# A change to a kernel

A Trainium2 kernel in raw Bass. Each change is traced through the code before it is run; then its result is given, and at the end why.

## The inputs

From the reference program:

~~~python
kernel_name = 'mk_prb_d2_jaxref_r8_879a21'
~~~

The reference program's inputs, by name, type and shape:

~~~text
L0_attn_inputs: float32 [4, 512, 512]
L0_attn_conv_w: float32 [3, 512, 384]
L0_attn_conv_b: float32 [384]
L0_attn_wq: float32 [128, 16, 64]
L0_attn_bq: float32 [16, 64]
L0_attn_wk: float32 [128, 16, 64]
L0_attn_bk: float32 [16, 64]
L0_attn_wv: float32 [128, 16, 64]
L0_attn_bv: float32 [16, 64]
L0_attn_wo: float32 [16, 64, 128]
L0_attn_bo: float32 [128]
L0_attn_proj_w: float32 [128, 512]
L0_attn_proj_b: float32 [512]
L0_ffn_W_base: float32 [512, 512]
L0_ffn_b_base: float32 [512]
L0_ffn_W_router: float32 [8, 512]
L0_ffn_A_stack: float32 [8, 16, 512]
L0_ffn_B_stack: float32 [8, 512, 16]
L1_attn_wq: float32 [512, 512]
L1_attn_bq: float32 [512]
L1_attn_wk: float32 [512, 512]
L1_attn_bk: float32 [512]
L1_attn_wv: float32 [512, 512]
L1_attn_bv: float32 [512]
L1_attn_wl: float32 [512, 512]
L1_attn_bl: float32 [512]
L1_ffn_qweight_gu: uint32 [64, 2752]
L1_ffn_qzeros_gu: uint32 [4, 344]
L1_ffn_scales_gu: float32 [4, 2752]
L1_ffn_g_idx_gu: int32 [512]
L1_ffn_qweight_down: uint32 [172, 512]
L1_ffn_qzeros_down: uint32 [10, 64]
L1_ffn_scales_down: float32 [10, 512]
L1_ffn_g_idx_down: int32 [1376]
~~~

## The kernel

This version passes the check below. Parts that the changes do not touch are left out, as marked.

~~~python
from contextlib import ExitStack
import concourse.bass as bass
from concourse import mybir
F32 = mybir.dt.float32
F32R = mybir.dt.float32r
BF16 = mybir.dt.bfloat16
U32 = mybir.dt.uint32
I32 = mybir.dt.int32
ALU = mybir.AluOpType
ACT = mybir.ActivationFunctionType
AX_X = mybir.AxisListType.X
P = 128
NSEQ, L, D = 4, 512, 512
NT = L // P
KD = D // P
# ... lines 16 to 18 left out
HG = 4
# ... lines 20 to 22 left out
NE, RANK = 8, 16
# ... lines 24 to 37 left out
N_A = C_B + D
# ... lines 39 to 42 left out
N_BF = 36
# ... lines 44 to 60 left out
def layer0(nc, x, w0, bias_f, proj_b, base_b, ident, ident_bf, causal, iota8, x1_dram):
    with ExitStack() as ctx:
        def sb(name, shape, dt=F32):
            return ctx.enter_context(nc.sbuf_tensor(name, shape, dt))
        def sem(name):
            return ctx.enter_context(nc.semaphore(name))
        w_hi = sb("w0_hi", [P, N_A], F32R)
        w_lo = sb("w0_lo", [P, N_A], F32R)
        xin = sb("xin", [P, 2, D])
        xres = sb("xres", [P, 2, D])
        xT_hi = sb("xT_hi", [P, KD, L + 2], F32R)
        xT_lo = sb("xT_lo", [P, KD, L + 2], F32R)
# ... lines 73 to 86 left out
        bf = sb("bf", [P, N_BF])
        brow = sb("brow", [P, D])
        brow2 = sb("brow2", [P, D])
        idf = sb("idf", [P, P])
# ... lines 91 to 114 left out
        stage = qh[:].rearrange("p a b t -> p (a b t)").rearrange("p (s n) -> p s n", s=2)
        const_in, carrier = sem("const_in"), sem("carrier")
        w_in = [sem(f"w_in{s}") for s in range(2)]
        x_in = [sem(f"x_in{s}") for s in range(2)]
# ... lines 119 to 132 left out
        def carry(eng):
            eng.sem_inc(carrier, 1)
# ... lines 135 to 143 left out
        with nc.Block() as block:
# ... lines 145 to 226 left out
            def _(act):
# ... lines 228 to 248 left out
                def exps(i, s):
                    act.wait_ge(nmx_ready, STEPS * i + s + 1)
                    act.wait_ge(tr_full, STEPS * i + max(0, s - 2))
                    for h in range(HG):
                        e = act.activation(prob[:, s % 3, h * P:(h + 1) * P], ps[:, SC + s % 2, h * P:(h + 1) * P], ACT.Exp,
                                           bias=nmx[:, s % 3, h:h + 1], scale=DH0 ** -0.5, accum_out=sums[:, s % 3, h:h + 1])
                    e.then_inc(exp_done, 1)
# ... lines 256 to 295 left out
            def _(dve):
# ... lines 297 to 317 left out
                def kv(i, hg):
                    dve.wait_ge(av_done, STEPS * i + max(0, NBLK * (hg - 1)))
                    for hp in range(2):
                        u = use_act(hg, 2 + hp)
                        full(i, u)
                        dve.tensor_scalar(kh[DH0:P, hg % 2, hp, 1, :], ps[DH0:P, u % 2, :],
                                          bf[DH0:P, B_K + 2 * hg + hp:B_K + 2 * hg + hp + 1], None, ALU.add).then_inc(mm_dve, 1)
# ... lines 325 to 379 left out
                def o_los(i, hg):
                    for hp in range(2):
                        dve.wait_ge(o_hi_ready, 2 * NHG * i + 2 * hg + hp + 1)
                        dve.scalar_tensor_tensor(o_lo[:, hp, :], ps[:, AV + hp, :], bf[:, B_V + 2 * hg + hp:B_V + 2 * hg + hp + 1],
                                                 o_hi[:, hp, :].bitcast(F32), ALU.add, ALU.subtract).then_inc(o_lo_ready, 1)
                def body(i, last):
                    for m in range(3):
                        acted(i, m)
                        dve.scalar_tensor_tensor(c_lo[:, m, :], ps[:, m % 2, :], bf[:, B_CONV + m:B_CONV + m + 1],
                                                 c_hi[:, m, :].bitcast(F32), ALU.add, ALU.subtract).then_inc(mm_dve, 1)
# ... lines 390 to 406 left out
                    dve.tensor_tensor(hT_lo[:], ps[:, U_HT % 2, :], hT_hi[:].bitcast(F32), ALU.subtract).then_inc(mm_dve, 1)
                    dve.wait_ge(a_hi_ready, i + 1)
                    dve.scalar_tensor_tensor(a_lo[:], ps[:, WO, :], bf[:, B_O:B_O + 1], a_hi[:].bitcast(F32), ALU.add, ALU.subtract).then_inc(a_lo_ready, 1)
# ... lines 410 to 417 left out
                with dve.Fori(0, N_WCH // 2) as j:
                    for s in range(2):
                        dve.wait_ge(w_hi_ready, 2 * j + s + 1)
                        c = bass.ds((2 * j + s) * WCH, WCH)
                        dve.tensor_tensor(w_lo[:, c], stage[:, s, 0:WCH], w_hi[:, c].bitcast(F32), ALU.subtract).then_inc(w_lo_ready, 1)
                norm_pair(1, True)
                dve.wait_ge(const_in, 16 * 7)
# ... lines 425 to 431 left out
            def _(pe):
# ... lines 433 to 445 left out
                def qkv(i, hg):
# ... lines 447 to 459 left out
                def scores(i, s):
# ... lines 461 to 477 left out
                def weighted(i, s):
                    hg, b = s // NBLK, s % NBLK
                    pe.wait_ge(probT_ready, STEPS * i + s + 1)
                    if b == 0:
                        pe.wait_ge(mm_dve, (DVE_USES - NT) * i + freed("D", use_act(hg, 5) + 1))
                        pe.wait_ge(o_lo_ready, 2 * NHG * i + 2 * hg)
                    for h in range(HG):
                        r = DH0 * (h % 2)
                        last = pe.matmul(ps[r:r + DH0, AV + h // 2, b * P:(b + 1) * P], vh[:, hg % 2, b, h * DH0:(h + 1) * DH0],
                                         probT[:, s % 2, h * P:(h + 1) * P], start=True, stop=True, skip_group_check=True)
                    last.then_inc(av_done, 1)
# ... lines 489 to 496 left out
                def body(i, last_seq):
                    pe.wait_ge(xT_lo_ready, KD * i + KD)
# ... lines 499 to 531 left out
                    for t in range(NT):
                        u = U_X1 + t
                        take(i, u)
                        tok = slice(1 + t * P, 1 + (t + 1) * P)
                        ts = slice(t * P, (t + 1) * P)
                        for k in range(KD):
                            split3(pe, ps[:, u % 2, :], (xT_hi[:, k, tok], xT_lo[:, k, tok]), wt(C_BASE + k * D, D), k == 0, False)
# ... lines 539 to 547 left out
                pe.wait_ge(const_in, 16 * 7)
                pe.wait_ge(zeroed, 5)
                transposes_in(0)
                body(0, False)
                with pe.Fori(1, NSEQ - 1) as i:
# ... lines 553 to 560 stand in the diff
TPG = 4
NG = P // TPG
NCH = NT
# ... lines 564 to 566 left out
def attention1(nc, x1_dram, w1, bias_f, bv1, ident, q3, k3, v3, xT_dram, ctx_dram):
    with ExitStack() as ctx:
        def sb(name, shape, dt=F32):
            return ctx.enter_context(nc.sbuf_tensor(name, shape, dt))
        def sem(name):
            return ctx.enter_context(nc.semaphore(name))
        w_hi = sb("w1_hi", [P, N_B], F32R)
        w_lo = sb("w1_lo", [P, N_B], F32R)
        stage = sb("stage1", [P, 2, WCH1])
        xin = sb("xin1", [P, NT, D])
        xT_hi = sb("xT1_hi", [P, KD, L], F32R)
        xT_lo = sb("xT1_lo", [P, KD, L], F32R)
# ... lines 579 to 584 left out
        vb = sb("vb", [P, 2, NG, 2, TPG, 2, DH1], BF16)
        S = sb("S", [P, 2, NG, H1])
        T = sb("T", [P, NG * H1])
# ... lines 588 to 590 left out
        bf = sb("bf1", [P, N_BF])
        bvb = sb("bvb", [P, D])
        idf = sb("idf1", [P, P])
# ... lines 594 to 597 left out
        mv = sb("mv1", [P, NT, 2])
        veps = sb("veps1", [P, NT])
        rstd = sb("rstd1", [P, NT])
# ... lines 601 to 607 stand in the diff
        v_out = [sem(f"v_out{s}") for s in range(2)]
        xT_out = sem("xT_out")
        qk_in = [sem(f"qk_in{s}") for s in range(2)]
        v_in = [sem(f"v_in{s}") for s in range(2)]
        cx_out = [sem(f"cx_out{s}") for s in range(2)]
        names = ("w_hi_ready1 w_lo_ready1 zeroed1 mhalf_set1 st_done1 ve_ready1 rstd_ready1 xn_ready1 xt_done1 xT_hi_ready1 "
                 "xT_lo_ready1 mm_full1 hi_ready r_ready mid_ready lo_ready y_ready sc_full1 mx_ready1 sub_ready exp_ready "
                 "sum_ready rs_ready p_ready T_ready ph_ready T_rest pm_ready pl_ready av_done1 o_ready otr_full cx_ready")
        s_ = {n: sem(n) for n in names.split()}
# ... lines 617 to 644 stand in the diff
                        sp.dma_start(own[:, :, 0, :, :].rearrange("t g w d -> t g (w d)"), view[:, :, 0:2 * DH1]).then_inc(v_in[s], 16)
                        sp.dma_start(own[:, :, 1, 0, :], view[:, :, 2 * DH1:3 * DH1]).then_inc(v_in[s], 16)
                def store_ctx(a, c):
                    sp.wait_ge(s_["cx_ready"], 2 * NCH * a + 2 * c + 2)
                    for b in range(OB):
                        view = ctx_dram[bass.ds(a, 1), c * P + b * NG:c * P + (b + 1) * NG, :].rearrange("o t (h d) -> h (o t) d", d=DH1)
                        sp.dma_start(view, cx[32 * b:32 * b + 32, c % 2, :, :]).then_inc(cx_out[c % 2], 16)
                def store_qkv(i, u):
                    sp.wait_ge(s_["lo_ready"], NU * i + u + 1)
                    if u < 8:
                        dst = q3 if u < 4 else k3
                        view = dst[bass.ds(i, 1), :, (u % 4) * P:(u % 4 + 1) * P, :].rearrange("o w p t -> p (o w) t")
                        sp.dma_start(view, qk3[:, u % 2, :, :]).then_inc(qk_out[u % 2], 16)
                    else:
# ... lines 659 to 705 stand in the diff
                    v = S[:, c % 2, :, :]
                    pool.tensor_tensor(v, v, spread(rs[:], H1), ALU.mult).then_inc(s_["p_ready"], 1)
                def last_part(a, c):
                    pool.wait_ge(s_["pm_ready"], NCH * a + c + 1)
                    pool.tensor_tensor(pp[:, c % 2, 2, :], T[:], pp[:, c % 2, 1, :], ALU.subtract).then_inc(s_["pl_ready"], 1)
                def parts(i, u):
                    if u >= 8:
                        pool.wait_ge(s_["hi_ready"], NU * i + u + 1)
                        rv = rf[:, u % 2, :].rearrange("p (t d) -> p t d", d=DH1)
                        pool.tensor_tensor(rv, yf[:, u % 2, :].rearrange("p (t d) -> p t d", d=DH1), vp3[:, u % 2, :, 0, :], ALU.subtract).then_inc(s_["r_ready"], 1)
                    pool.wait_ge(s_["mid_ready"], NU * i + u + 1)
                    if u < 8:
                        pool.tensor_tensor(qk3[:, u % 2, 2, :], rf[:, u % 2, :], qk3[:, u % 2, 1, :], ALU.subtract).then_inc(s_["lo_ready"], 1)
# ... lines 719 to 746 stand in the diff
                        act.wait_ge(s_["mm_full1"], NU * i + u + 1)
                        act.wait_ge(qk_out[s], 64 * i + 16 * (u // 2))
                        act.activation(qk3[:, s, 0, :], ps[:, MM + s, :], ACT.Identity, bias=bf[:, B_Q1 + u:B_Q1 + u + 1]).then_inc(s_["hi_ready"], 1)
                    else:
                        act.wait_ge(s_["y_ready"], 4 * i + u - 8 + 1)
                        act.wait_ge(v_out[s], 32 * i + 16 * ((u - 8) // 2))
                        act.activation(vp3[:, s, :, 0, :], yf[:, s, :].rearrange("p (t d) -> p t d", d=DH1), ACT.Copy).then_inc(s_["hi_ready"], 1)
                def mid_part(i, u):
                    s = u % 2
                    act.wait_ge(s_["r_ready"], NU * i + u + 1)
                    if u < 8:
                        act.activation(qk3[:, s, 1, :], rf[:, s, :], ACT.Copy).then_inc(s_["mid_ready"], 1)
                    else:
                        act.activation(vp3[:, s, :, 1, :], rf[:, s, :].rearrange("p (t d) -> p t d", d=DH1), ACT.Copy).then_inc(s_["mid_ready"], 1)
                def exps(a, c):
# ... lines 762 to 771 stand in the diff
                    act.wait_ge(s_["av_done1"], NCH * a + c + 1)
                    act.wait_ge(s_["otr_full"], NCH * a + c)
# ... lines 774 to 817 stand in the diff
                        dve.bn_stats(stats[:, t, :], xin[:, t, :]).then_inc(s_["st_done1"], 1)
                    for t in range(NT):
                        dve.wait_ge(s_["st_done1"], 2 * NT * i + NT)
                        carry(dve)
                        dve.bn_aggr(mv[:, t, :], stats[:, t, :]).then_inc(s_["st_done1"], 1)
                    dve.wait_ge(s_["st_done1"], 2 * NT * i + 2 * NT)
                    dve.tensor_scalar(veps[:], mv[:, :, 1], EPS, None, ALU.add).then_inc(s_["ve_ready1"], 1)
# ... lines 825 to 830 stand in the diff
                def rest(i, u):
                    s = u % 2
                    dve.wait_ge(s_["lo_ready"], NU * i + max(0, u - 1))
                    if u < 8:
                        dve.wait_ge(s_["hi_ready"], NU * i + u + 1)
                        dve.scalar_tensor_tensor(rf[:, s, :], ps[:, MM + s, :], bf[:, B_Q1 + u:B_Q1 + u + 1], qk3[:, s, 0, :], ALU.add, ALU.subtract).then_inc(s_["r_ready"], 1)
                    else:
                        dve.wait_ge(s_["mm_full1"], NU * i + u + 1)
                        dve.tensor_tensor(yf[:, s, :], ps[:, MM + s, :], bvb[:], ALU.add).then_inc(s_["y_ready"], 1)
                def max_sub(a, c):
                    dve.wait_ge(s_["sc_full1"], NCH * a + c + 1)
                    for hf in range(2):
                        g = slice(hf * HB, (hf + 1) * HB)
                        v = ps[:, SC + hf, :].rearrange("p (g t) -> p g t", t=H1)
                        dve.tensor_reduce(mx[:, g], v, AX_X, ALU.max).then_inc(s_["mx_ready1"], 1)
                    for hf in range(2):
                        g = slice(hf * HB, (hf + 1) * HB)
                        v = ps[:, SC + hf, :].rearrange("p (g t) -> p g t", t=H1)
                        dve.wait_ge(s_["mx_ready1"], 2 * NCH * a + 2 * c + 2)
                        dve.tensor_tensor(S[:, c % 2, g, :], v, spread(mx[:, g], H1), ALU.subtract).then_inc(s_["sub_ready"], 1)
# ... lines 851 to 855 left out
                    dve.reciprocal(rs[:], sm[:]).then_inc(s_["rs_ready"], 1)
                def turn(a, c):
# ... lines 858 to 863 stand in the diff
                    dve.wait_ge(s_["otr_full"], NCH * a + c + 1)
                    dve.wait_ge(cx_out[c % 2], 16 * OB * (2 * a + c // 2))
# ... lines 866 to 896 stand in the diff
                    pe.wait_ge(s_["xn_ready1"], NT * i + NT)
                    for k in range(KD):
                        if k < 2:
                            pe.wait_ge(s_["y_ready"], 4 * i)
                        else:
                            pe.wait_ge(s_["xT_lo_ready1"], KD * i + k - 1)
                        for t in range(NT):
# ... lines 904 to 921 stand in the diff
                def scores(a, c):
                    s = c % 2
                    pe.wait_ge(qk_in[s], 16 * 12 * (2 * a + c // 2 + 1))
                    pe.wait_ge(s_["sub_ready"], 2 * NCH * a + 2 * c)
                    for g in range(NG):
                        for q in range(TPG):
                            t = TPG * g + q
                            col = (g % HB) * H1
                            last = pe.matmul(ps[32 * q:32 * q + 32, SC + g // HB, col:col + H1], qb[:, s, :, t], kb[:, s, :, t],
                                             start=True, stop=True, skip_group_check=True)
                    last.then_inc(s_["sc_full1"], 1)
                def weighted(a, c):
# ... lines 934 to 937 left out
                    for g in range(NG):
                        out = ps[:, OUT + g // HB, (g % HB) * H1:(g % HB + 1) * H1]
                        p3 = [pp[:, s, w, g * H1:(g + 1) * H1] for w in range(3)]
                        v_hm, v_l0 = (vb[:, s, g, n, :, :, :].rearrange("p q w d -> p (q w d)") for n in range(2))
# ... lines 942 to 944 left out
                    last.then_inc(s_["av_done1"], 1)
                def transposes_out(a, c):
                    pe.wait_ge(s_["o_ready"], 2 * NCH * a + 2 * c + 2)
                    pe.wait_ge(s_["cx_ready"], 2 * NCH * a + 2 * c)
# ... lines 949 to 982 stand in the diff
CC = 256
NPACK = 8
G_GU, G_D = D // P, INTER // P
def gu_chunks():
    return [(c, min(CC, INTER - c)) for c in range(0, INTER, CC)]
def dequant(nc, w, qw_gu, qz_gu, sc_gu, gi_gu, qw_d, qz_d, sc_d, gi_d):
    gu_hi, gu_lo, d_hi, d_lo = w
    tables = [("gu", c, n) for c, n in gu_chunks()] + [("d", 0, D)]
    units = [(n, k) for n, (kind, _, _) in enumerate(tables) for k in range(KD if kind == "gu" else FT)]
    with ExitStack() as ctx:
        def sb(name, shape, dt=F32):
            return ctx.enter_context(nc.sbuf_tensor(name, shape, dt))
        def sem(name):
            return ctx.enter_context(nc.semaphore(name))
        stage = sb("stage2", [P, 2, 512], U32)
        nib = sb("nib", [P, 2, 512], U32)
        wz = sb("wz", [P, 2, 512])
        wf = sb("wf", [P, 2, 512])
        shift = sb("shift", [P, 1], U32)
        part = sb("part", [G_D, 1])
# ... lines 1003 to 1041 left out
        with nc.Block() as block:
            @block.sync
            def _(sp):
                for kind, src, g, n in (("gu", gi_gu, G_GU, D), ("d", gi_d, G_D, INTER)):
                    sp.dma_start(gi[kind][:], bass.AP(src.tensor, 0, [[0, g], [1, n]])).then_inc(gi_in, 16)
# ... lines 1047 to 1055 left out
                for u, (n, k) in enumerate(units):
# ... lines 1057 to 1062 left out
                    for c, t, m in pieces(n):
                        src = bass.AP(qw.tensor, (k * P // NPACK) * cols + c, [[cols, rows(u) // NPACK], [0, NPACK], [1, m]])
                        sp.dma_start(stage[0:rows(u), u % 2, t:t + m], src).then_inc(q_in[u % 2], 16)
# ... lines 1066 to 1070 left out
            def _(pool):
                pool.iota(shift[:], [[0, 1]], base=0, channel_multiplier=4).then_inc(iota_done, 1)
                pool.iota(part[:], [[0, 1]], base=0, channel_multiplier=1, allow_small_or_imprecise_dtypes=True).then_inc(iota_done, 1)
                for u in range(len(units)):
# ... lines 1075 to 1077 left out
                    pool.tensor_tensor(lo, v, hi.bitcast(F32), ALU.subtract).then_inc(wq_lo_done, 1)
            @block.scalar
            def _(act):
                def table(n):
                    s, g = n % 2, groups(n)
                    act.wait_ge(tab_in[s], 16 * tab_loads(s, n + 1))
                    act.activation(s_hi[0:g, s, 0:width(n)], sraw[0:g, s, 0:width(n)], ACT.Copy).then_inc(s_hi_done, 1)
                table(0)
                for u, (n, k) in enumerate(units):
# ... lines 1087 to 1090 left out
                    act.activation(hi, wf[0:rows(u), u % 2, 0:2 * m].rearrange("p (s n) -> p s n", s=2), ACT.Copy).then_inc(wq_hi_done, 1)
            @block.vector
            def _(dve):
# ... lines 1094 to 1109 left out
                def table(n):
                    s, g, m = n % 2, groups(n), width(n)
                    dve.wait_ge(s_hi_done, n + 1)
                    dve.tensor_tensor(s_lo[0:g, s, 0:m], sraw[0:g, s, 0:m], s_hi[0:g, s, 0:m].bitcast(F32), ALU.subtract).then_inc(s_lo_done, 1)
# ... lines 1114 to 1118 left out
                def nibbles(u):
# ... lines 1120 to 1122 left out
                    dve.tensor_scalar(nib[0:r, u % 2, 0:m], stage[0:r, u % 2, 0:m], shift[0:r, :], 15, ALU.logical_shift_right, ALU.bitwise_and).then_inc(nib_done, 1)
# ... lines 1124 to 1126 left out
                for u, (n, k) in enumerate(units):
# ... lines 1128 to 1135 left out
                    dve.tensor_tensor(wz[0:r, u % 2, 0:m], nib[0:r, u % 2, 0:m], ps[0:r, b + 1, 0:m], ALU.subtract).then_inc(wz_done, 1)
# ... lines 1137 to 1155 left out
def feed_forward(nc, w, x1_dram, ctx_dram, xT_dram, out):
    gu_hi, gu_lo, d_hi, d_lo = w
    with ExitStack() as ctx:
        def sb(name, shape, dt=F32):
            return ctx.enter_context(nc.sbuf_tensor(name, shape, dt))
        def sem(name):
            return ctx.enter_context(nc.semaphore(name))
        xT_hi = sb("xT2_hi", [P, KD, L], F32R)
        xT_lo = sb("xT2_lo", [P, KD, L], F32R)
# ... lines 1165 to 1180 left out
        with nc.Block() as block:
            @block.sync
            def _(sp):
                def body(i):
                    sp.wait_ge(gu_full, FT * i)
                    for n, t in enumerate((xT_hi, xT_lo)):
                        sp.dma_start(t[:].rearrange("p k t -> p (k t)").bitcast(F32), xT_dram[bass.ds(i, 1), n, :, :].rearrange("o p n -> (o p) n")).then_inc(xT_in, 16)
                    sp.wait_ge(out_out, 64 * i)
                    for dst, src in ((xa, x1_dram), (xb, ctx_dram)):
                        sp.dma_start(dst[:], src[bass.ds(i * L, L), :].rearrange("(t p) d -> p t d", p=P)).then_inc(res_in, 16)
                    for t in range(NT):
                        sp.wait_ge(y_done, NT * i + t + 1)
                        sp.dma_start(out[bass.ds(i * L + t * P, P), :], xa[:, t, :]).then_inc(out_out, 16)
# ... lines 1194 to 1196 left out
                sp.wait_ge(out_out, 64 * NSEQ)
            @block.gpsimd
            def _(pool):
                def body(i):
                    pool.wait_ge(res_in, 32 * i + 32)
                    for t in range(NT):
                        pool.tensor_tensor(xa[:, t, :], xa[:, t, :], xb[:, t, :], ALU.add).then_inc(res_sum, 1)
                    for m in range(FT):
                        r = rows(m)
                        pool.wait_ge(h_hi_done, FT * i + m + 1)
                        pool.tensor_tensor(h_lo[0:r, m % 2, :], hf[0:r, m % 2, :], h_hi[0:r, m % 2, :].bitcast(F32), ALU.subtract).then_inc(h_lo_done, 1)
# ... lines 1208 to 1211 left out
            def _(act):
# ... lines 1213 to 1217 left out
                def body(i):
                    for m in range(FT):
                        r = rows(m)
                        gate_tanh(i, m)
                        act.wait_ge(hf_done, FT * i + m + 1)
                        act.wait_ge(down_done, FT * i + max(0, m - 1))
                        act.activation(h_hi[0:r, m % 2, :], hf[0:r, m % 2, :], ACT.Copy).then_inc(h_hi_done, 1)
# ... lines 1225 to 1271 left out
def block_kernel(nc, x, w0, bias_f, proj_b, base_b, w1, bv1, qw_gu, qz_gu, sc_gu, gi_gu, qw_d, qz_d, sc_d, gi_d,
# ... lines 1273 to 1275 left out
    x1_dram = scratch("x1_dram", [NSEQ * L, D])
    ctx_dram = scratch("ctx_dram", [NSEQ, L, D])
    xT_dram = scratch("xT_dram", [NSEQ, 2, P, KD * L])
# ... lines 1279 to 1282 left out
    attention1(nc, x1_dram, w1, bias_f, bv1, ident, q3, k3, v3, xT_dram, ctx_dram)
    with ExitStack() as ctx:
        w = [ctx.enter_context(nc.sbuf_tensor(n, s, F32R)) for n, s in
             (("gu_hi", [P, KD, 2 * INTER]), ("gu_lo", [P, KD, 2 * INTER]), ("d_hi", [P, FT, D]), ("d_lo", [P, FT, D]))]
        dequant(nc, w, qw_gu, qz_gu, sc_gu, gi_gu, qw_d, qz_d, sc_d, gi_d)
        feed_forward(nc, w, x1_dram, ctx_dram.rearrange("s t d -> (s t) d"), xT_dram, out)
def tiles(a):
    import numpy as np
    return np.ascontiguousarray(a.reshape(-1, P, a.shape[1]).transpose(1, 0, 2).reshape(P, -1))
def kernel(**inputs):
    import ml_dtypes
    import numpy as np
    import concourse.bacc as bacc
    from concourse.bass_utils import run_bass_kernel_spmd
    a = {k: np.asarray(v) for k, v in inputs.items()}
    w0 = np.concatenate([
        tiles(a["L0_attn_conv_w"].reshape(TAPS * D, 3 * W)),
        a["L0_attn_wq"].reshape(W, H0 * DH0), a["L0_attn_wk"].reshape(W, H0 * DH0), a["L0_attn_wv"].reshape(W, H0 * DH0),
        tiles(a["L0_attn_wo"].reshape(H0 * DH0, W)), a["L0_attn_proj_w"], tiles(a["L0_ffn_W_base"].T),
        tiles(np.concatenate([a["L0_ffn_A_stack"].reshape(ER, D).T, a["L0_ffn_W_router"].T, np.zeros((D, AR - ER - NE), np.float32)], 1)),
# ... lines 1303 to 1309 stand in the diff
        "proj_b": a["L0_attn_proj_b"], "base_b": a["L0_ffn_b_base"], "w1": w1, "bv1": a["L1_attn_bv"],
        "qw_gu": a["L1_ffn_qweight_gu"], "qz_gu": a["L1_ffn_qzeros_gu"], "sc_gu": a["L1_ffn_scales_gu"], "gi_gu": a["L1_ffn_g_idx_gu"],
        "qw_d": a["L1_ffn_qweight_down"], "qz_d": a["L1_ffn_qzeros_down"], "sc_d": a["L1_ffn_scales_down"], "gi_d": a["L1_ffn_g_idx_down"],
        "ident": np.eye(P, dtype=np.float32), "ident_bf": np.eye(P).astype(ml_dtypes.bfloat16),
        "causal": np.tile(above, (1, HG)), "iota8": np.tile(np.arange(NE, dtype=np.float32), (P, NT)),
    }
    arrays = {k: np.ascontiguousarray(v) for k, v in arrays.items()}
    nc = bacc.Bacc("TRN2", target_bir_lowering=False, num_devices=1)
    args = {k: nc.dram_tensor(k, v.shape, mybir.dt.from_np(v.dtype), kind="ExternalInput").ap() for k, v in arrays.items()}
    out = nc.dram_tensor("out", [NSEQ * L, D], F32, kind="ExternalOutput").ap()
    block_kernel(nc, **args, out=out)
    r = run_bass_kernel_spmd(nc, [arrays], core_ids=[0])
    return r.results[0]["out"].reshape(NSEQ, L, D)
~~~

## The check

Each version is built for the chip and then run in the instruction-level simulator with its race detector on. The run must end, and the outputs must be finite and agree with the reference within bounds. A version can fail by a data race, a semaphore race, a deadlock, NaN or inf, wrong values, a read of memory that it has not written, or a refusal by the build. The simulator fills memory that was never written with NaN and refuses most reads of bytes that still belong to an earlier tile. The race detector takes semaphore waits and drains, with what follows from them, as order. Queue order serves between TensorE's matmuls and transposes, except in the row-tile case below; on another engine it does not order a compute instruction's write after an earlier compute instruction's read, whatever the distance. It also counts as data races, when nothing orders them, two engines on one PSUM bank and 32-partition quadrant, reads included; two matmuls from different row tiles of one tiling mode into one bank and quadrant; and two Pool instructions in which different Q7 cores both read or both write the same 16 partitions, the cores being counted from each operand's start partition. A wait on an engine's compute instruction covers its earlier compute instructions. Most reads of SBUF or PSUM bytes last written under another tensor's name are refused, padding included.

## Change 1, to the kernel above

~~~diff
--- before.py
+++ after.py
@@ -553,8 +553,9 @@
                     body(i, False)
                 body(NSEQ - 1, True)
 N_B = KD * 3 * D
-WCH1 = 768
+WCH1 = 1024
 N_WCH1 = N_B // WCH1
+WCH1_Q = KD * D // WCH1
 QPARTS = (0, 0, 0, 1, 1, 2)
 KPARTS = (0, 1, 2, 0, 1, 0)
 KS = len(QPARTS) * DH1
@@ -601,7 +602,7 @@
         mhalf = sb("mhalf1", [P, NT])
         ps = ctx.enter_context(nc.psum_tensor("ps1", [P, 8, 512], F32))
         MM, SC, OUT, TR = 0, 2, 4, 6
-        const_in, carrier = sem("const1_in"), sem("carrier1")
+        const_in, ident_in, carrier = sem("const1_in"), sem("ident1_in"), sem("carrier1")
         w_in = [sem(f"w1_in{s}") for s in range(2)]
         x_in = sem("x1_in")
         qk_out = [sem(f"qk_out{s}") for s in range(2)]
@@ -617,28 +618,45 @@
         def carry(eng):
             eng.sem_inc(carrier, 1)
         NU = 12
+        def chunk(i, c, lag):
+            return (i - 1, c - lag) if c >= lag else (i - 2, c - lag + NCH)
+        def has(i, c, lag, att, carried):
+            return att if c >= lag else carried
+        def upto(n):
+            return max(0, n) if isinstance(n, int) else n
         with nc.Block() as block:
             @block.sync
             def _(sp):
-                sp.dma_start(bf[:], bias_f).then_inc(const_in, 16)
-                sp.dma_start(idf[:], ident).then_inc(const_in, 16)
-                sp.dma_start(bvb[:], bass.AP(bv1.tensor, 0, [[0, P], [1, D]])).then_inc(const_in, 16)
+                sp.dma_start(xin[:], x1_dram[0:L, :].rearrange("(t p) d -> p t d", p=P)).then_inc(x_in, 16)
+                sp.dma_start(idf[:], ident).then_inc(ident_in, 16)
                 for j in range(N_WCH1):
                     s = j % 2
                     if j >= 2:
                         sp.wait_ge(s_["w_hi_ready1"], j - 1)
                         sp.wait_ge(s_["w_lo_ready1"], j - 1)
                     sp.dma_start(stage[:, s, :], w1[:, j * WCH1:(j + 1) * WCH1]).then_inc(w_in[s], 16)
+                    if j == 1:
+                        sp.dma_start(bf[:], bias_f).then_inc(const_in, 16)
+                        sp.dma_start(bvb[:], bass.AP(bv1.tensor, 0, [[0, P], [1, D]])).then_inc(const_in, 16)
                 def load_qk(a, c):
                     s = c % 2
-                    sp.wait_ge(s_["sc_full1"], NCH * a + max(0, c - 1))
+                    if c == 0:
+                        for o in range(2):
+                            sp.wait_ge(qk_out[o], 64 * a + 64)
+                            carry(sp)
+                    sp.wait_ge(s_["sc_full1"], upto(NCH * a + c - 1))
                     for dst, src, parts in ((qb, q3, QPARTS), (kb, k3, KPARTS)):
                         for j, part in enumerate(parts):
                             view = src[bass.ds(a, 1), part, :, c * P:(c + 1) * P].rearrange("o (h d) t -> d (o h) t", d=DH1)
                             sp.dma_start(dst[DH1 * j:DH1 * (j + 1), s, :, :], view).then_inc(qk_in[s], 16)
                 def load_v(a, c):
                     s = c % 2
-                    sp.wait_ge(s_["av_done1"], NCH * a + max(0, c - 1))
+                    if c == 0:
+                        sp.wait_ge(s_["zeroed1"], 1)
+                        for o in range(2):
+                            sp.wait_ge(v_out[o], 32 * a + 32)
+                            carry(sp)
+                    sp.wait_ge(s_["av_done1"], upto(NCH * a + c - 1))
                     for q in range(TPG):
                         view = v3[bass.ds(a, 1), c * P:(c + 1) * P, :, :].rearrange("o (g q) t n -> (o q) t g n", q=TPG)[q]
                         own = vb[32 * q:32 * q + 32, s, :, :, q, :, :]
@@ -659,47 +677,39 @@
                         t = u - 8
                         view = v3[bass.ds(i, 1), t * P:(t + 1) * P, :, :].rearrange("o p t n -> (o p) t n")
                         sp.dma_start(view, vp3[:, u % 2, :, :, :].rearrange("p t w d -> p t (w d)")).then_inc(v_out[u % 2], 16)
-                def body(i, qkv, att):
+                def body(i, qkv, att, carried):
                     if qkv:
-                        sp.wait_ge(s_["xt_done1"], KD * i)
-                        sp.dma_start(xin[:], x1_dram[bass.ds(i * L, L), :].rearrange("(t p) d -> p t d", p=P)).then_inc(x_in, 16)
-                    if att:
-                        for s in range(2):
-                            sp.wait_ge(qk_out[s], 64 * i)
-                            carry(sp)
-                            sp.wait_ge(v_out[s], 32 * i)
-                        for c in range(2):
-                            load_qk(i - 1, c)
-                            load_v(i - 1, c)
-                    if qkv:
+                        if not (isinstance(i, int) and i == 0):
+                            sp.wait_ge(s_["xt_done1"], KD * i)
+                            sp.dma_start(xin[:], x1_dram[bass.ds(i * L, L), :].rearrange("(t p) d -> p t d", p=P)).then_inc(x_in, 16)
                         sp.wait_ge(s_["xT_lo_ready1"], KD * i + KD)
-                        sp.dma_start(xT_dram[bass.ds(i, 1), 0, :, :].rearrange("o p n -> (o p) n"), xT_hi[:].rearrange("p k t -> p (k t)").bitcast(F32)).then_inc(xT_out, 16)
-                        sp.dma_start(xT_dram[bass.ds(i, 1), 1, :, :].rearrange("o p n -> (o p) n"), xT_lo[:].rearrange("p k t -> p (k t)").bitcast(F32)).then_inc(xT_out, 16)
+                        for part, xT in ((0, xT_hi), (1, xT_lo)):
+                            view = xT_dram[bass.ds(i, 1), part, :, :].rearrange("o p n -> (o p) n")
+                            sp.dma_start(view, xT[:].rearrange("p k t -> p (k t)").bitcast(F32)).then_inc(xT_out, 16)
                     for c in range(NCH):
-                        if att and 1 <= c < NCH - 1:
+                        if att and c < NCH - 1:
                             load_qk(i - 1, c + 1)
+                        if qkv and c == NCH - 1:
+                            load_qk(i, 0)
+                        if has(i, c, 1, att, carried):
+                            load_v(*chunk(i, c, 1))
+                        if has(i, c, 3, att, carried):
+                            store_ctx(*chunk(i, c, 3))
                         if qkv:
                             for u in range(3 * c, 3 * c + 3):
                                 store_qkv(i, u)
-                        if att and 1 <= c < NCH - 1:
-                            load_v(i - 1, c + 1)
-                        if att and c >= 2:
-                            store_ctx(i - 1, c - 2)
-                    if att:
-                        store_ctx(i - 1, NCH - 2)
-                        store_ctx(i - 1, NCH - 1)
-                body(0, True, False)
-                body(1, True, True)
+                body(0, True, False, False)
+                body(1, True, True, False)
                 with sp.Fori(2, NSEQ) as i:
-                    body(i, True, True)
-                body(NSEQ, False, True)
+                    body(i, True, True, True)
+                body(NSEQ, False, True, True)
+                body(NSEQ + 1, False, False, True)
                 sp.wait_ge(xT_out, 32 * NSEQ)
                 for s in range(2):
                     sp.wait_ge(cx_out[s], 16 * OB * NCH // 2 * NSEQ)
             @block.gpsimd
             def _(pool):
                 pool.memset(mhalf[:], -0.5).then_inc(s_["mhalf_set1"], 1)
-                pool.memset(vb[:].rearrange("p s g n q w d -> p (s g n q w d)").bitcast(U32), 0).then_inc(s_["zeroed1"], 1)
                 pool.wait_ge(s_["mhalf_set1"], 1)
                 def normalise(a, c):
                     pool.wait_ge(s_["rs_ready"], NCH * a + c + 1)
@@ -719,28 +729,34 @@
                     else:
                         rv = rf[:, u % 2, :].rearrange("p (t d) -> p t d", d=DH1)
                         pool.tensor_tensor(vp3[:, u % 2, :, 2, :], rv, vp3[:, u % 2, :, 1, :], ALU.subtract).then_inc(s_["lo_ready"], 1)
-                def body(i, qkv, att):
+                def body(i, qkv, att, carried):
                     if qkv:
                         pool.wait_ge(s_["ve_ready1"], i + 1)
                         pool.tensor_tensor(rstd[:], veps[:], mhalf[:], ALU.pow).then_inc(s_["rstd_ready1"], 1)
+                        if isinstance(i, int) and i == 0:
+                            pool.memset(vb[:].rearrange("p s g n q w d -> p (s g n q w d)").bitcast(U32), 0).then_inc(s_["zeroed1"], 1)
                     for c in range(NCH):
                         if qkv:
-                            for u in range(3 * c, 3 * c + 3):
-                                parts(i, u)
+                            parts(i, 3 * c)
+                            parts(i, 3 * c + 1)
                         if att:
                             normalise(i - 1, c)
-                            last_part(i - 1, c)
-                body(0, True, False)
-                body(1, True, True)
+                        if has(i, c, 1, att, carried):
+                            last_part(*chunk(i, c, 1))
+                        if qkv:
+                            parts(i, 3 * c + 2)
+                body(0, True, False, False)
+                body(1, True, True, False)
                 with pool.Fori(2, NSEQ) as i:
-                    body(i, True, True)
-                body(NSEQ, False, True)
+                    body(i, True, True, True)
+                body(NSEQ, False, True, True)
+                body(NSEQ + 1, False, False, True)
             @block.scalar
             def _(act):
-                for j in range(N_WCH1):
-                    act.wait_ge(w_in[j % 2], 16 * (j // 2) + 16)
-                    act.activation(w_hi[:, j * WCH1:(j + 1) * WCH1], stage[:, j % 2, :], ACT.Copy).then_inc(s_["w_hi_ready1"], 1)
-                act.wait_ge(const_in, 48)
+                def w_his(steps):
+                    for j in steps:
+                        act.wait_ge(w_in[j % 2], 16 * (j // 2) + 16)
+                        act.activation(w_hi[:, j * WCH1:(j + 1) * WCH1], stage[:, j % 2, :], ACT.Copy).then_inc(s_["w_hi_ready1"], 1)
                 def first_part(i, u):
                     s = u % 2
                     if u < 8:
@@ -762,10 +778,11 @@
                     act.wait_ge(s_["sub_ready"], 2 * NCH * a + 2 * c + 2)
                     v = S[:, c % 2, :, :].rearrange("p g t -> p (g t)")
                     act.activation(v, v, ACT.Exp, scale=DH1 ** -0.5).then_inc(s_["exp_ready"], 1)
-                def prob_parts(a, c):
+                def prob_hi(a, c):
                     act.wait_ge(s_["T_ready"], NCH * a + c + 1)
-                    act.wait_ge(s_["av_done1"], NCH * a + max(0, c - 1))
+                    act.wait_ge(s_["av_done1"], upto(NCH * a + c - 1))
                     act.activation(pp[:, c % 2, 0, :], T[:], ACT.Copy).then_inc(s_["ph_ready"], 1)
+                def prob_mid(a, c):
                     act.wait_ge(s_["T_rest"], NCH * a + c + 1)
                     act.activation(pp[:, c % 2, 1, :], T[:], ACT.Copy).then_inc(s_["pm_ready"], 1)
                 def o_copy(a, c):
@@ -774,44 +791,55 @@
                     for hf in range(2):
                         act.activation(osb[:, :, 2 * hf:2 * hf + 2, :].rearrange("p a b h -> p b a h"),
                                        ps[:, OUT + hf, :].rearrange("p (b a h) -> p b a h", b=2, h=H1), ACT.Copy).then_inc(s_["o_ready"], 1)
-                def body(i, qkv, att):
-                    if att:
-                        exps(i - 1, 0)
+                def body(i, qkv, att, carried):
+                    if isinstance(i, int) and i == 0:
+                        w_his(range(WCH1_Q))
+                    if has(i, 0, 1, att, carried):
+                        prob_hi(*chunk(i, 0, 1))
+                    if has(i, 0, 2, att, carried):
+                        o_copy(*chunk(i, 0, 2))
                     if qkv:
                         act.wait_ge(xT_out, 32 * i)
                         act.wait_ge(s_["mm_full1"], NU * i)
                         for k in range(KD):
                             act.wait_ge(s_["xt_done1"], KD * i + k + 1)
                             act.activation(xT_hi[:, k, :], ps[:, MM + k % 2, :], ACT.Copy).then_inc(s_["xT_hi_ready1"], 1)
+                    if isinstance(i, int) and i == 0:
+                        w_his(range(WCH1_Q, N_WCH1))
+                        act.wait_ge(const_in, 32)
                     for c in range(NCH):
+                        u = 3 * c
                         if qkv:
-                            u = 3 * c
                             first_part(i, u)
+                            mid_part(i, u)
+                        if c > 0 and has(i, c, 1, att, carried):
+                            prob_hi(*chunk(i, c, 1))
+                        if qkv:
                             first_part(i, u + 1)
-                            mid_part(i, u)
+                        if att:
+                            exps(i - 1, c)
+                        if qkv:
                             mid_part(i, u + 1)
+                        if has(i, c, 1, att, carried):
+                            prob_mid(*chunk(i, c, 1))
+                        if c > 0 and has(i, c, 2, att, carried):
+                            o_copy(*chunk(i, c, 2))
+                        if qkv:
                             first_part(i, u + 2)
                             mid_part(i, u + 2)
-                        if att:
-                            if c >= 1:
-                                o_copy(i - 1, c - 1)
-                            if c + 1 < NCH:
-                                exps(i - 1, c + 1)
-                            prob_parts(i - 1, c)
-                    if att:
-                        o_copy(i - 1, NCH - 1)
-                body(0, True, False)
-                body(1, True, True)
+                body(0, True, False, False)
+                body(1, True, True, False)
                 with act.Fori(2, NSEQ) as i:
-                    body(i, True, True)
-                body(NSEQ, False, True)
+                    body(i, True, True, True)
+                body(NSEQ, False, True, True)
+                body(NSEQ + 1, False, False, True)
             @block.vector
             def _(dve):
-                for j in range(N_WCH1):
-                    dve.wait_ge(s_["w_hi_ready1"], j + 1)
-                    c = slice(j * WCH1, (j + 1) * WCH1)
-                    dve.tensor_tensor(w_lo[:, c], stage[:, j % 2, :], w_hi[:, c].bitcast(F32), ALU.subtract).then_inc(s_["w_lo_ready1"], 1)
-                dve.wait_ge(const_in, 48)
+                def w_los(steps):
+                    for j in steps:
+                        dve.wait_ge(s_["w_hi_ready1"], j + 1)
+                        c = slice(j * WCH1, (j + 1) * WCH1)
+                        dve.tensor_tensor(w_lo[:, c], stage[:, j % 2, :], w_hi[:, c].bitcast(F32), ALU.subtract).then_inc(s_["w_lo_ready1"], 1)
                 def norm(i):
                     dve.wait_ge(x_in, 16 * i + 16)
                     for t in range(NT):
@@ -825,6 +853,7 @@
                     dve.wait_ge(s_["rstd_ready1"], i + 1)
                     for t in range(NT):
                         dve.tensor_scalar(xin[:, t, :], xin[:, t, :], mv[:, t, 0:1], rstd[:, t:t + 1], ALU.subtract, ALU.mult).then_inc(s_["xn_ready1"], 1)
+                def xT_los(i):
                     for k in range(KD):
                         dve.wait_ge(s_["xT_hi_ready1"], KD * i + k + 1)
                         dve.tensor_tensor(xT_lo[:, k, :], ps[:, MM + k % 2, :], xT_hi[:, k, :].bitcast(F32), ALU.subtract).then_inc(s_["xT_lo_ready1"], 1)
@@ -858,6 +887,7 @@
                     dve.wait_ge(s_["p_ready"], NCH * a + c + 1)
                     dve.wait_ge(s_["pl_ready"], NCH * a + c)
                     dve.transpose(T[:], S[:, c % 2, :, :].rearrange("p g t -> p (g t)")).then_inc(s_["T_ready"], 1)
+                def prob_rest(a, c):
                     dve.wait_ge(s_["ph_ready"], NCH * a + c + 1)
                     dve.tensor_tensor(T[:], T[:], pp[:, c % 2, 0, :], ALU.subtract).then_inc(s_["T_rest"], 1)
                 def fold(a, c):
@@ -866,31 +896,42 @@
                     for hf in range(2):
                         v = ps[:, TR + hf, :].rearrange("p (n w d) -> p n d w", w=2, d=DH1)
                         dve.tensor_reduce(cx[:, c % 2, hf * HB:(hf + 1) * HB, :], v, AX_X, ALU.add).then_inc(s_["cx_ready"], 1)
-                def body(i, qkv, att):
-                    if att:
-                        max_sub(i - 1, 0)
+                def body(i, qkv, att, carried):
                     if qkv:
                         norm(i)
+                    if has(i, 0, 1, att, carried):
+                        turn(*chunk(i, 0, 1))
+                    if isinstance(i, int) and i == 0:
+                        w_los(range(WCH1_Q))
+                    if qkv:
+                        xT_los(i)
+                    if isinstance(i, int) and i == 0:
+                        w_los(range(WCH1_Q, N_WCH1))
+                        dve.wait_ge(const_in, 32)
                     for c in range(NCH):
+                        u = 3 * c
+                        if qkv:
+                            rest(i, u)
+                        if c > 0 and has(i, c, 1, att, carried):
+                            turn(*chunk(i, c, 1))
+                        if att:
+                            max_sub(i - 1, c)
+                        if has(i, c, 1, att, carried):
+                            prob_rest(*chunk(i, c, 1))
+                        if qkv:
+                            rest(i, u + 1)
                         if att:
                             sums(i - 1, c)
                         if qkv:
-                            for u in range(3 * c, 3 * c + 3):
-                                rest(i, u)
-                        if att:
-                            if c + 1 < NCH:
-                                max_sub(i - 1, c + 1)
-                            turn(i - 1, c)
-                            if c >= 2:
-                                fold(i - 1, c - 2)
-                    if att:
-                        fold(i - 1, NCH - 2)
-                        fold(i - 1, NCH - 1)
-                body(0, True, False)
-                body(1, True, True)
+                            rest(i, u + 2)
+                        if has(i, c, 2, att, carried):
+                            fold(*chunk(i, c, 2))
+                body(0, True, False, False)
+                body(1, True, True, False)
                 with dve.Fori(2, NSEQ) as i:
-                    body(i, True, True)
-                body(NSEQ, False, True)
+                    body(i, True, True, True)
+                body(NSEQ, False, True, True)
+                body(NSEQ + 1, False, False, True)
             @block.tensor
             def _(pe):
                 def transposes_in(i):
@@ -904,18 +945,20 @@
                             last = pe.transpose(ps[:, MM + k % 2, t * P:(t + 1) * P], xin[:, t, k * P:(k + 1) * P], idf[:])
                         last.then_inc(s_["xt_done1"], 1)
                 def project(i, u):
-                    if u < 2:
-                        pe.wait_ge(s_["xT_lo_ready1"], KD * i + KD)
-                    elif u < 10:
+                    if 2 <= u < 10:
                         pe.wait_ge(s_["r_ready"], NU * i + u - 1)
-                    else:
+                    elif u >= 10:
                         pe.wait_ge(s_["y_ready"], 4 * i + u - 9)
+                    if isinstance(i, int) and i == 0 and u % 4 == 0:
+                        pe.wait_ge(s_["w_lo_ready1"], WCH1_Q * (u // 4 + 1))
                     for k in range(KD):
+                        if u == 0 and k in (0, KD - 1):
+                            pe.wait_ge(s_["xT_lo_ready1"], KD * i + max(KD - 1, k + 1))
                         if u < 8:
-                            c = k * 3 * D + u * P
+                            c = (u // 4 * KD + k) * D + u % 4 * P
                             last = split3(pe, ps[:, MM + u % 2, :], (w_hi[:, c:c + P], w_lo[:, c:c + P]), (xT_hi[:, k, :], xT_lo[:, k, :]), k == 0, k == KD - 1)
                         else:
-                            c = k * 3 * D + 2 * D
+                            c = (2 * KD + k) * D
                             t = slice((u - 8) * P, (u - 7) * P)
                             last = split3(pe, ps[:, MM + u % 2, :], (xT_hi[:, k, t], xT_lo[:, k, t]), (w_hi[:, c:c + D], w_lo[:, c:c + D]), k == 0, k == KD - 1)
                     last.then_inc(s_["mm_full1"], 1)
@@ -949,34 +992,34 @@
                     for o in range(OA):
                         last = pe.transpose(ps[:, TR + o // 4, (o % 4) * P:(o % 4 + 1) * P], osb[:, o, :, :].rearrange("p b h -> p (b h)"), idf[:])
                     last.then_inc(s_["otr_full"], 1)
-                def body(i, qkv, att):
+                def body(i, qkv, att, carried):
                     if att:
                         scores(i - 1, 0)
+                    if has(i, 0, 2, att, carried):
+                        weighted(*chunk(i, 0, 2))
                     if qkv:
                         transposes_in(i)
                     for c in range(NCH):
+                        u = 3 * c
                         if qkv:
-                            for u in range(3 * c, 3 * c + 3):
-                                project(i, u)
-                        if att:
-                            if c + 1 < NCH:
-                                scores(i - 1, c + 1)
-                            if c >= 1:
-                                weighted(i - 1, c - 1)
-                            if c >= 2:
-                                transposes_out(i - 1, c - 2)
-                    if att:
-                        weighted(i - 1, NCH - 1)
-                        transposes_out(i - 1, NCH - 2)
-                        transposes_out(i - 1, NCH - 1)
-                pe.wait_ge(const_in, 48)
-                pe.wait_ge(s_["w_lo_ready1"], N_WCH1)
-                pe.wait_ge(s_["zeroed1"], 1)
-                body(0, True, False)
-                body(1, True, True)
+                            project(i, u)
+                        if att and c > 0:
+                            scores(i - 1, c)
+                        if qkv:
+                            project(i, u + 1)
+                        if c > 0 and has(i, c, 2, att, carried):
+                            weighted(*chunk(i, c, 2))
+                        if qkv:
+                            project(i, u + 2)
+                        if has(i, c, 2, att, carried):
+                            transposes_out(*chunk(i, c, 2))
+                pe.wait_ge(ident_in, 16)
+                body(0, True, False, False)
+                body(1, True, True, False)
                 with pe.Fori(2, NSEQ) as i:
-                    body(i, True, True)
-                body(NSEQ, False, True)
+                    body(i, True, True, True)
+                body(NSEQ, False, True, True)
+                body(NSEQ + 1, False, False, True)
 INTER = 1376
 FT = -(-INTER // P)
 FR = INTER - (FT - 1) * P
@@ -1303,7 +1346,7 @@
         a["L0_ffn_B_stack"].transpose(0, 2, 1).reshape(ER, D)], 1)
     bias_f = np.concatenate([a[n].reshape(-1, P).T for n in (
         "L0_attn_conv_b", "L0_attn_bq", "L0_attn_bk", "L0_attn_bv", "L0_attn_bo", "L1_attn_bq", "L1_attn_bk")], 1)
-    w1 = tiles(np.concatenate([a["L1_attn_wq"].T, a["L1_attn_wk"].T, a["L1_attn_wv"].T], 1))
+    w1 = np.concatenate([tiles(a[n].T) for n in ("L1_attn_wq", "L1_attn_wk", "L1_attn_wv")], 1)
     above = np.where(np.arange(P)[None, :] <= np.arange(P)[:, None], 0.0, -1e30).astype(ml_dtypes.bfloat16)
     arrays = {
         "x": a["L0_attn_inputs"].reshape(NSEQ * L, D), "w0": w0, "bias_f": bias_f,
~~~

### Trace

1. The diff in order.
- Constants: `WCH1` 768→1024, so `N_WCH1` = 6144/1024 = 6; new `WCH1_Q` = 2048/1024 = 2.
- Semaphores: `ident_in` splits from `const_in`, whose total becomes 32.
- Helpers `chunk`, `has`, `upto`.
- SP: `xin` for sequence 0 loads first; `bf`/`bvb` go after weight chunk 1; `load_qk`, `load_v`, `store_ctx` are re-staggered with new DRAM waits.
- Pool: the `vb` memset moves into body 0; `last_part` lags 1.
- ACT and DVE: weight split in two pieces, `prob_parts` and `turn` split, lags 1 and 2.
- PE: `project` waits and weight columns, lags 2; initial waits shrink.
- Host: `w1` is laid out matrix by matrix.

2. Space. `stage1` grows 2*256*4 = 2048 bytes per partition. The total cannot be formed exactly, as lines 579 to 584 and 588 to 597 are partly left out. Sizes implied by use give about 200 KiB against about 208 KiB usable: weights 48, stage 8, `xin` 8, xT 16, `vb` 32, `S`/`T` 12, q/k 32, `pp` 12, unit buffers about 20, `osb`/`cx` 8, constants and small ones about 3. No overflow shows.

3. Weight layout. Host columns are Q at 0, K at 2048, V at 4096, each k-tile 512 wide. Unit u=5, k=2 gives c=(1*4+2)*512+128 = 3200, K matrix tile 2, column 128. V gives (8+k)*512. Waits are `WCH1_Q * (u // 4 + 1)`: u=0→2, u=4→4, u=8→6 chunks. `w_hi` is covered because `w_lo` waits on `w_hi_ready1`. Values agree.

4. Start-up cycle? SP at j=2 waits for w_hi and w_lo ≥1. ACT does chunks 0,1 first; DVE does `norm(0)`, then 0,1. `norm(0)` needs `x_in` 16 (first DMA) and Pool's rstd, which needs only `ve_ready1`. Chunk j=4 waits for 3, from ACT after the four xT copies; those need PE transposes, which need `ident_in` and `xn_ready1`. DVE supplies `xT_lo_ready1` before its second piece. None needs chunks 2 to 5. `const_in` 32 is awaited by ACT and DVE before `bf` and `bvb` are read; PE's `idf` has 16 on `ident_in`. Closed.

5. Does project u=0 start too early? At k=0 it waits for 4i+3: tiles 0 to 2 are in SBUF and bank 0 (tiles 0, 2) is drained. Tile 3 may still be in bank 1, while the matmuls write bank 0. At k=3 it waits for 4i+4. Unit 1 then owns bank 1. Units 2 to 9 wait for r_ready u-1, units 10, 11 for y_ready 1, 2, so each bank's last reader has finished.

6. Chunk mapping. Body i, lag 1, c=0 gives (i-2,3); lag 2 gives (i-2,2),(i-2,3); lag 3 gives (i-2,1..3). Body 1 has `carried` False, body 5 has only carried chunks. `load_v`: bodies 1 to 4 take chunks 0,1,2 and bodies 2 to 5 take chunk 3. Stores end at (3,3) in body 5, c=2. Each chunk occurs once. The final SP wait 16*OB*8 matches.

7. `load_qk(i,0)` at slot 3: are q3/k3 in DRAM? `qk_out[o]` ≥ 64i+64 means all four stores of each parity; u≤7 were issued by slot 2. Slot reuse: sc_full 4i-1 is (i-1,2), the last reader of slot 0. For c=1 it is 4a, through (a-1,3). For i=0, `upto(-1)` is 0. Two loads of one parity never overlap, since the next waits for scores that consumed the former.

8. `load_v(a,0)` waits for `zeroed1`, both `v_out` at 32a+32, and av_done 4a-1 = (a-1,2), slot 0's last reader. The removed PE wait on `zeroed1`: the zero bytes of `vb` reach PE through Pool, SP's wait, the DMA and `v_in`. PE's own wait lies in left-out lines 934 to 937, unchanged; it is taken as unaltered.

9. Cycle within a middle slot, body 2, c=1 (u=3,4,5)? ACT: first 3, mid 3, prob_hi(1,0)... index check: chunk(2,1,1) = (1,0), and T_ready 5 comes from DVE `turn(1,0)` after `rest(3)`. That needs p_ready from Pool slot 0 and pl_ready 4 from `last_part(0,3)` in slot 0. `max_sub(1,1)` follows, then `prob_rest` needs ph_ready, issued by ACT before `first_part(4)`. `exps` needs `max_sub`; mid 4 needs `rest(4)`, which needs Pool `parts(3)`. `sums` needs exp. Pool does parts 3, 4, normalise, last_part(1,0), whose pm_ready follows T_rest, then parts 5. `rest(5)` needs lo of unit 4... its count 12i+4 is units 0 to 3 only, which precede. No cycle.

10. PE and SP in that slot: project 3, scores(1,1) (sub_ready 10), project 4, weighted(0,3), project 5, transposes_out(0,3). prob parts of (0,3) came at slot 0; v of (0,3) was loaded in SP slot 0. ACT's `o_copy(0,3)` precedes first 5, and PE's weighted precedes project 5. DVE's fold at slot end needs cx_out for (0,1), stored in SP slot 0. In slot 3, SP's `load_v(1,2)` waits for weighted(1,0), PE slot 2, needing stores no later than slot 2. Body start: PE's weighted(0,2), ACT's prob_hi(0,3) waiting av_done 2, and o_copy(0,2) waiting otr_full 2 all use work finished in body 1. Closed.

11. Units 8 to 11 in the new order: mid 8 needs Pool's r, which needs hi 8, which needs y. Pool reaches parts 8 after last_part(c=2), whose pm_ready ACT gives before first 8. `r_ready` has two writers, but DVE's unit 0 waits for lo_ready 12i, which follows all Pool r increments.

12. Same-engine overwrites. Does DVE's `max_sub(c)` overwrite `S` slot c%2 unordered after the transpose of c-2? `turn(c-1)`, just before it, waits pl_ready through c-2, downstream of that T_ready. At c=0 `turn(i-2,3)` waits through (i-2,2). The same turn's p_ready(c-1) orders `mx`, `rs` and `sm` reuse. `T` is rewritten only after pl_ready of the former chunk, hence after ACT and Pool read it. Were `xT_hi` bytes still being stored? ACT waits xT_out 32i.

13. `pp`: prob_hi(a,0) now waits 4a-1, weighted(a-1,2), the last reader of slot 0; c=1 waits for 4a. `osb` waits otr_full; TR waits cx_ready; `cx` waits cx_out. OUT: transposes_out(c), with o_ready, sits before weighted(c+1). `xin` for i≥1 waits xt_done 4i. `mv` reuse is ordered through xn_ready, xt_done and x_in.

14. Tail: body 4 without qkv runs scores(3,0..3) and the carried parts; body 5 does load_v(3,3), turn, prob parts, weighted(3,2) and (3,3), folds and stores. Register expressions start at i=2, so i-2 ≥ 0.

15. No fault is found. The riskiest access is `max_sub` rewriting `S` in the re-ordered DVE stream; `dve.wait_ge(s_["pl_ready"], NCH * a + c)` in the preceding `turn` closes it. What remains is the unseen waits in `weighted` and the unprinted part of the space sum. The forecast is a pass.

Verdict before the run: it passes the check (chance of passing: 88 in 100).

### Result

The version passed the check.

## Why change 1 passed

A near version failed with a data race:

~~~text
PsumBankConflict: PSUM bank conflict (core 0): Activation READ(ps1) and the earlier PE WRITE(ps1) both use PSUM bank 0, partitions 0-31, and nothing orders them: the earlier instruction is PE instruction #2198 and engine Activation is only synchronized with PE instructions through #2188.
Prior Instruction I-6778 :  PE Matmult out=[dt.float32@ps1_set:[[4096, 128], [1, 512]]] in=[dt.float32r@xT1_hi_set+512:[[2048, 128], [1, 512]], dt.float32r@w1_lo_set+512:[[6144, 128], [1, 128]]] start_tensor_calc=False stop_tensor_calc=False tile_size=(128, 128) tile_position=(0, 0) 
[cut]
~~~

From that version to this one:

~~~diff
--- before.py
+++ after.py
@@ -953,6 +953,6 @@
                         pe.wait_ge(s_["w_lo_ready1"], WCH1_Q * (u // 4 + 1))
                     for k in range(KD):
-                        if u < 2:
-                            pe.wait_ge(s_["xT_lo_ready1"], KD * i + (KD if u == 1 else k + 1))
+                        if u == 0 and k in (0, KD - 1):
+                            pe.wait_ge(s_["xT_lo_ready1"], KD * i + max(KD - 1, k + 1))
                         if u < 8:
                             c = (u // 4 * KD + k) * D + u % 4 * P
~~~

The tightest place is the start of `project` for unit 0. `transposes_in` puts the four transposed tiles in `ps[:, MM + k % 2, ...]`, so tiles 0 and 2 use bank 0 and tiles 1 and 3 use bank 1. Unit 0 accumulates in bank 0.

The line `pe.wait_ge(s_["xT_lo_ready1"], KD * i + max(KD - 1, k + 1))` asks for 4i+3 before the first matmul. By then DVE has subtracted tile 2, and DVE had waited on `xT_hi_ready1`, so ACT has read it too. At k = 3 the same line asks for 4i+4. That covers tile 3 and frees bank 1 for unit 1, which follows on the same PE queue.

The near version asked unit 0 for only `k + 1`. That count shows that the matmul's operands are in SBUF, but not that bank 0 is drained. The message names a PE Matmult into bank 0 with `xT1_hi_set+512` and `w1_lo_set+512`, which is unit 0, k = 1, allowed at 4i+2. The conflicting Activation READ of bank 0 is likely the copy of tile 2 into `xT_hi`.

The rule, two engines on one bank and quadrant needing an order, comes from the check and the message. The Trainium skill's PSUM page says the same, reads included. The other lags close through their printed waits, apart from those of `weighted`, which are left out.

On a chip. No chip run of this version is shown, and a pass in the simulator leaves that open.

The trace in hindsight. The forecast was right. Step 5 decided it: 4i+3 drains tiles 0 and 2 from bank 0, and 4i+4 frees bank 1.

Step 9 is false in "`rest(4)`, which needs Pool `parts(3)`": `rest` waits for `lo_ready` 12i+3, which is units 0 to 2, so `parts(2)` suffices. Step 10 is false in "all use work finished in body 1": `o_copy(0,2)` also waits for `av_done1` 3, and `weighted(0,2)` gives that at the start of body 2. Likewise `prob_hi(0,3)` also waits for `T_ready` 4, which `turn(0,3)` gives in body 2. None of these makes a cycle.

Step 8 rested on the left-out waits in `weighted`, and step 2 on a partly unseen space sum. The pass settles both for the build and the simulator. Step 15 ranked `S` as riskiest; the near run points to bank 0.

To carry over. When a consumer's wait is loosened to per-tile counts and its output reuses the PSUM banks that staged those tiles, check that the first count also covers the last reader of the output bank, besides the operand about to be read.
